# A change to a kernel

A Trainium2 kernel in raw Bass. Each change is traced through the code before it is run; then its result is given, and at the end why.

## The inputs

From the reference program:

~~~python
kernel_name = 'mk_hybrid_d1_jaxref_r4_9d0803'
~~~

The reference program's inputs, by name, type and shape:

~~~text
L0_attn_a_x: float32 [2, 2048, 256]
L0_attn_a_Wq: float32 [256, 256]
L0_attn_a_bq: float32 [256]
L0_attn_a_Wk: float32 [256, 64]
L0_attn_a_bk: float32 [64]
L0_attn_a_Wv: float32 [256, 64]
L0_attn_a_bv: float32 [64]
L0_attn_a_Wo: float32 [256, 256]
L0_attn_a_bo: float32 [256]
L0_attn_b_Wq: float32 [256, 256]
L0_attn_b_Wk: float32 [256, 256]
L0_attn_b_Wv: float32 [256, 256]
L0_attn_b_Wo: float32 [256, 256]
L0_attn_b_Wg1: float32 [256, 16]
L0_attn_b_Wg2: float32 [16, 256]
L0_attn_b_ln_w: float32 [256]
L0_attn_b_ln_b: float32 [256]
L0_ffn_cn_w1: float32 [256, 256]
L0_ffn_cn_b1: float32 [256]
L0_ffn_cn_w2: float32 [256, 128]
L0_ffn_cn_b2: float32 [128]
L0_ffn_cn_w3: float32 [128, 64]
L0_ffn_cn_b3: float32 [64]
L0_ffn_cn_w4: float32 [64, 1]
L0_ffn_cn_b4: float32 [1]
L0_ffn_gc_w1: float32 [256, 128]
L0_ffn_gc_b1: float32 [128]
L0_ffn_gc_w2: float32 [128, 64]
L0_ffn_gc_b2: float32 [64]
L0_ffn_gc_w3: float32 [64, 1]
L0_ffn_gc_b3: float32 [1]
L0_ffn_adaptive_range: float32 [1]
~~~

## The kernel

This version passes the check below. Parts that the changes do not touch are left out, as marked.

~~~python
from contextlib import ExitStack
import numpy as np
import concourse.bass as bass
from concourse import mybir
F32 = mybir.dt.float32
BF16 = mybir.dt.bfloat16
ACT = mybir.ActivationFunctionType
ALU = mybir.AluOpType
AX_X = mybir.AxisListType.X
P = 128
BATCH, SEQ, DIM = 2, 2048, 256
TOKENS = BATCH * SEQ
KT = DIM // P
CH = 512
NCH = TOKENS // CH
HEADS, KV_HEADS, HD = 16, 4, 16
GROUP = HEADS // KV_HEADS
KVD = KV_HEADS * HD
EPS = 1e-5
CPG = SEQ // CH
NKV = BATCH * KV_HEADS
STEPS = NKV * CPG
KTILES = SEQ // P
UNITS = KTILES * GROUP
QT = CH // P
KC = SEQ // CH
MAXU = GROUP * QT * KC
REDUCED = MAXU + 1
SWAPS = (MAXU // 2, MAXU // 2 + 2)
EARLY = (STEPS - KV_HEADS) * GROUP
HALF = P // 2
JP = GROUP // 2
# ... lines 33 to 40 stand in the diff
FN = CYCLES * NCH
AHEAD = 16
NEG = 2 * GROUP * QT
S_BANK, S_RING = 3, 4
GLOBAL_AT = (5, 9)
Y_LAG = 6
LAG = 3
TILES = TOKENS // P
TPB = SEQ // P
HPK = P // HD
def hybrid_block(nc, x, wq, bq, wk, bk, wv, bv, wo, bo, lq, lk, lv, lo, g1, g2, ln_w, ln_b,
                 c1, d1, c2, d2, c3, d3, c4, d4, e1, f1, e2, f2, e3, f3, ar,
                 ident_in, cos_in, sin_in, causal_in, head_in, diag_in, sign_in, out):
    with ExitStack() as ctx:
        def sb(name, shape, dt=F32):
            return ctx.enter_context(nc.sbuf_tensor(name, shape, dt))
        def sem(name):
            return ctx.enter_context(nc.semaphore(name))
        q_scr = nc.dram_tensor("q_scr", [STEPS, GROUP, 3, HD, CH], BF16, kind="Internal").ap()
        k_scr = nc.dram_tensor("k_scr", [NKV, 3, HD, SEQ], BF16, kind="Internal").ap()
        o_scr = nc.dram_tensor("o_scr", [STEPS, GROUP, 32, CH], F32, kind="Internal").ap()
        inv_scr = nc.dram_tensor("inv_scr", [STEPS * GROUP, CH], F32, kind="Internal").ap()
        ps = ctx.enter_context(nc.psum_tensor("ps", [P, 8, CH], F32))
        X = sb("X", [P, TILES, DIM])
        YT = sb("YT", [P, KT, TOKENS])
        ident = sb("ident", [P, P])
        wq_s = sb("wq_s", [P, KT, DIM])
        wkk_s = sb("wkk_s", [P, KT, 2 * KVD])
# ... lines 69 to 99 left out
        first_weights = [
            (wq_s[:], tiled(wq)),
            (wkk_s[:, :, 0:KVD], tiled(wk)), (wkk_s[:, :, KVD:2 * KVD], tiled(wk)), (wv_s[:], tiled(wv)),
# ... lines 103 to 106 left out
        weights = [
# ... lines 108 to 115 left out
            (last_c[0:64, 0:1], c4), (last_c[64:P, 0:1], c4), (e1_s[:], tiled(e1)), (e2_s[:], e2),
# ... lines 117 to 135 left out
        den = sb("den", [P, CH])
        den_last = sb("den_last", [P, (P - EARLY) * CH // P])
        o_sb = sb("o_sb", [P, 2, CH])
        mx = sb("mx", [P, 2, MAXU])
# ... lines 140 to 148 left out
        WORK = 13 * 1024
        work = sb("work", [P, WORK])
        at = [0]
        def take(*shape, dt=F32):
            n = int(np.prod(shape))
            words = n if dt == F32 else n // 2
            ap = work[:, at[0]:at[0] + words]
            at[0] += words
            assert at[0] <= WORK, at[0]
            if dt != F32:
                ap = ap.bitcast(dt)
            names = "abcd"[:len(shape)]
            return ap.rearrange(f"p ({' '.join(names)}) -> p {' '.join(names)}", **dict(zip(names, shape)))
        qkf_a = take(2, 3, CH)
# ... lines 163 to 175 stand in the diff
        vst = take(2, KTILES, 32)
        at[0] = max(at[0], projections_end, WORK - 2 * SEQ)
        ka, qa = take(2, SEQ, dt=BF16), take(2, JP, CH, dt=BF16)
        def prob(u):
            return YT[:, u % 8 // CPG, u % CPG * CH:(u % CPG + 1) * CH]
        at[0] = WORK - 2 * SEQ
        a_in, a_inv = take(2, KT, CH), take(2, KT, CH)
        at[0] = 0
        h1, h2, h3 = take(2, KT, CH), take(4, CH), take(2, CH)
        th, cs, tw = take(NCH, CH), take(2, CH), take(2, KT, CH)
        at[0] = 0
        y_st8 = take(2, KT, P)
        qk_a, qk_r = take(2, 2 * DIM), take(2, 2 * DIM)
        rt = take(4, 2 * HEADS, HD // 2)
        gate, v_x = take(2, DIM), take(2, HEADS, 32)
        k_t, q_t = take(2, KT, P), take(2, KT, P)
        q_x = take(2, KT, P)
        e_m = take(4, 2 * KT, P)
        s_x = take(KT, P)
        o_t = take(KT, P)
        o_r, o_n = take(2, DIM), take(2, DIM)
        on_t = take(2, KT, P)
# ... lines 198 to 205 left out
        names = """id_ld w0_ld w_ld consts cols c_dve n_bn n_mv n_ve n_rs n_xn n_t n_y n_bo
            p_mm p_act p_res p_mid p_low p_val v_ones kb_ones a_mm a_max
            nm_hi nm_low nm_t m_ld qk_mm exp_ok pv_mm o_ev v_st den_ld den_inv inv_st o_norm o_mm
            o_res w_gt w_ge w_gm w_gs f_csum f_sum f_g f_ga f_cb f_h1 f_a1 f_h2 f_a2 f_h3 f_a3 f_z f_th f_cs f_tw f_up f_out
            l_par l_vz l_ys l_qk l_vg l_silu l_v l_gate l_rt l_rope l_t l_kt l_qt l_qx l_e l_em
            l_o l_s l_sx l_oe l_ot l_r l_bn l_mv l_ve l_rs l_n l_y l_ye l_w l_x
            y_tr y_st """.split()
        S = {n: sem(n) for n in names}
        (id_ld, w0_ld, w_ld, consts, cols, c_dve, n_bn, n_mv, n_ve, n_rs, n_xn, n_t, n_y, n_bo,
         p_mm, p_act, p_res, p_mid, p_low, p_val, v_ones, kb_ones, a_mm, a_max,
         nm_hi, nm_low, nm_t, m_ld, qk_mm, exp_ok, pv_mm, o_ev, v_st, den_ld, den_inv, inv_st, o_norm, o_mm,
         o_res, w_gt, w_ge, w_gm, w_gs, f_csum, f_sum, f_g, f_ga, f_cb, f_h1, f_a1, f_h2, f_a2, f_h3, f_a3, f_z, f_th, f_cs, f_tw, f_up, f_out,
         l_par, l_vz, l_ys, l_qk, l_vg, l_silu, l_v, l_gate, l_rt, l_rope, l_t, l_kt, l_qt, l_qx, l_e, l_em,
         l_o, l_s, l_sx, l_oe, l_ot, l_r, l_bn, l_mv, l_ve, l_rs, l_n, l_y, l_ye, l_w, l_x,
# ... lines 220 to 226 stand in the diff
        def kv_of(s):
            return s // (CPG * KV_HEADS) * KV_HEADS + s % KV_HEADS
        bank_of, after_of = [], []
        oldest, used = [0, 1, 2], {b: b - 4 for b in range(3)}
        for x_ in range(MAXU):
            b_ = oldest[1 if x_ in SWAPS else 0]
            oldest = [o for o in oldest if o != b_] + [b_]
            bank_of.append(b_)
            after_of.append(used[b_] + 1)
# ... lines 236 to 251 stand in the diff
            return (7, 5)[h] if c == NCH - 1 else (2 * c + h) % 3
        def is_tile(m):
            return not isinstance(m, int) or 0 <= m < TILES
        def through_tiles(eng, visit):
            for n in range(4):
                visit(n, n % 2, n + 2)
            with eng.Fori(0, (TPB - 6) // 2) as i:
                visit(2 * i + 4, 0, 2 * i + 6)
                visit(2 * i + 5, 1, 2 * i + 7)
            for n in range(TPB - 2, TPB + 2):
                visit(n, n % 2, n + 2 - TPB)
            with eng.Fori(0, (TPB - 4) // 2) as i:
# ... lines 264 to 267 left out
        def wait(eng, s, value):
            if not isinstance(value, int) or value > 0:
                eng.wait_ge(s, value)
        block = ctx.enter_context(nc.Block())
        @block.sync
        def _(sp):
            xr = x.rearrange("b (c t p) f -> (b c) p t f", t=4, p=P)
            yr = out.rearrange("b (c t p) f -> (b c) p t f", t=4, p=P)
            sp.dma_start(ident[:], ident_in).then_inc(id_ld, 16)
            for c in range(NCH):
                sp.dma_start(X[:, tiles(c), :], xr[c]).then_inc(x_ld[c], 16)
                if c == 1:
                    for dst, src in first_weights:
# ... lines 281 to 295 stand in the diff
                        row = g * HALF + r * HD
                        sp.dma_start(qc[row:row + HD, p],
                                     q_scr[s, g:GROUP:2, q_part].rearrange("j d n -> d j n")).then_inc(done[p], 16)
                        sp.dma_start(kc[row:row + HD, p], k_scr[kv_of(s), k_part]).then_inc(done[p], 16)
            def load_scores(p, s):
                load_coarse(qb, kb, p, s, qb_ld)
                load_fine(p, s, qb_ld)
            def load_negated(p):
                for g in range(2):
                    for b in range(QT):
                        row, of = g * HALF + FINE, 32 * b + g * NEG // 2
                        sp.dma_start(qc[row:row + 2, p].rearrange("p j (t n) -> p (j t) n", n=P)[:, :, 32 * b:32 * b + 32],
                                     negt[of:of + NEG // 2, :]).then_inc(m_ld, 16)
# ... lines 309 to 335 stand in the diff
                    stored(sp, pt, c)
            def next_maxima(s, p):
                sp.wait_ge(nm_t, s + 2)
                load_negated(1 - p)
            def refill_max(s, p):
                sp.wait_ge(a_mm, MAXU * (s + 1))
                load_coarse(qa, ka, p, s + 2, qa_ld)
            def leave(s, p):
                sp.wait_ge(o_ev, s + 1)
                sp.dma_start(o_scr[s].rearrange("j r n -> (j r) n"), o_sb[:, p, :]).then_inc(o_st[p], 16)
            def refill(s, p):
                load_scores(p, s + 2)
            sp.wait_ge(nm_t, 1)
# ... lines 349 to 364 left out
            def load_sums(c):
                for kt in range(KT):
                    s = c * KV_HEADS + 2 * kt
                    sp.dma_start(a_in[:, c % 2, kt, :],
                                 o_scr[s:s + 2, :, 0:HD, :].rearrange("g j d n -> (g j) d n")).then_inc(o_ld[c % 2], 16)
            def load_inverses(c):
                for kt in range(KT):
                    r = (c * KV_HEADS + 2 * kt) * GROUP
                    sp.dma_start(a_inv[:, c % 2, kt, :],
                                 inv_scr[r:r + 2 * GROUP, :].rearrange("j (a n) -> j a n", a=1)
                                 .broadcast_to((2 * GROUP, HD, CH))).then_inc(o_ld[c % 2], 16)
# ... lines 376 to 399 left out
            sp.wait_ge(inv_st, 32)
            load_inverses(NCH - 1)
            for c in range(NCH):
                for h in range(2):
                    sp.wait_ge(f_out, 2 * (NCH + c) + h + 1)
                    sp.dma_start(yr[c][:, 2 * h:2 * h + 2], X[:, 4 * c + 2 * h:4 * c + 2 * h + 2, :]).then_inc(y_st, 16)
            sp.wait_ge(y_st, 16 * 2 * NCH)
        @block.tensor
        def _(pe):
            mm = pe.matmul
# ... lines 410 to 416 stand in the diff
                    pe.wait_ge(n_y, 2 * (g - 1) + kt + 1)
                for t in range(4):
                    m = pe.transpose(ps[:, turn_bank(st, c, kt), t * P:(t + 1) * P],
                                     xn[:, c % 2, t, kt * P:(kt + 1) * P], ident[:])
                m.then_inc(n_t, 1)
            def turn_chunk(st, c):
                pe.wait_ge(n_xn, st * NCH + c + 1)
# ... lines 424 to 455 stand in the diff
                g, kc_, qt, jp = x % 2, x // 2 % KC, x // 2 // KC % QT, x // 2 // KC // QT
                if x == 0:
                    pe.wait_ge(qa_ld[p], LOADED_MAX * (i + 1))
                wait(pe, a_max, REDUCED * s + after_of[x])
                rows = slice(g * HALF, g * HALF + COARSE)
                mm(ps[:, bank_of[x], :], qa[rows, p, jp, qt * P:(qt + 1) * P], ka[rows, p, kc_ * CH:(kc_ + 1) * CH],
                   start=True, stop=True).then_inc(a_mm, 1)
            def out_projection(c):
                if c == 0:
                    pe.wait_ge(a_max, REDUCED * STEPS - 1)
                    pe.wait_ge(w_ld, 16 * len(weights))
                if c == NCH - 1:
                    pe.wait_ge(w_gs, KT)
                    pe.wait_ge(n_y, 2 * (NCH + 5))
                pe.wait_ge(o_norm, c + 1)
                for h in range(2):
                    wait(pe, o_res, c - 1 + h)
                    for t in (2 * h, 2 * h + 1):
                        for kt in range(KT):
                            m = mm(ps[:, last_bank(c, h), (t % 2) * DIM:(t % 2 + 1) * DIM], a_in[:, c % 2, kt, t * P:(t + 1) * P],
                                   wo_s[:, kt, :], start=kt == 0, stop=kt == KT - 1)
                m.then_inc(o_mm, 1)
            def sums(s, p, t):
# ... lines 479 to 482 left out
                for j in range(GROUP):
                    m = mm(ps[32 * j:32 * j + 32, 7, :], vst[:, p, t, :], prob(GROUP * t + j),
                           start=t == 0, stop=t == KTILES - 1)
                m.then_inc(pv_mm, 1)
            def step(i, p, ahead, before=True):
                s = 2 * i + p
                def maxima(*those):
                    for x in those:
                        x += AHEAD
                        if x < MAXU and ahead >= 1:
                            max_mm(i + p, 1 - p, x)
                        if x >= MAXU and ahead >= 2:
                            max_mm(i + 1, p, x - MAXU)
                def scores(t, jp):
                    u = GROUP * t + 2 * jp
                    for g in range(2):
                        rows = slice(g * HALF, g * HALF + COARSE)
                        wait(pe, exp_ok, UNITS * s + u + g + 1 - S_RING)
                        mm(ps[:, S_BANK + (u + g) % S_RING, :], kb[rows, p, t * P:(t + 1) * P], qb[rows, p, jp, :],
# ... lines 502 to 504 left out
                    for g in range(2):
                        rows = slice(g * HALF, g * HALF + FINE_M)
                        mm(ps[:, S_BANK + (u + g) % S_RING, :], kc[rows, p, t * P:(t + 1) * P], qc[rows, p, jp, :],
                           start=False, stop=True).then_inc(qk_mm, 1)
                pe.wait_ge(qb_ld[p], LOADED * (i + 1))
                for t in range(KTILES):
                    maxima(4 * t, 4 * t + 1)
                    scores(t, 0)
                    scores(t, 1)
                    maxima(4 * t + 2, 4 * t + 3)
                    if ahead == 0 and t % 2 == 1 and t >= 3:
                        out_projection(t // 2 - 1)
                    if t >= 1:
                        sums(s, p, t - 1)
                    elif before:
                        sums(s - 1, 1 - p, KTILES - 1)
# ... lines 521 to 543 stand in the diff
            pe.wait_ge(p_act, 3 * NCH)
            pe.wait_ge(p_val, NCH)
            pe.wait_ge(kb_ones, 2)
            step(0, 0, 2, before=False)
            step(0, 1, 2)
            with pe.Fori(1, STEPS // 2 - 1) as i:
                step(i, 0, 2)
                step(i, 1, 2)
            step(STEPS // 2 - 1, 0, 1)
            step(STEPS // 2 - 1, 1, 0)
            sums(STEPS - 1, 1, KTILES - 1)
# ... lines 555 to 561 left out
            def gate_product():
                pe.wait_ge(w_ge, 1)
                for kt in range(KT):
                    m = mm(ps[:, 7, kt * DIM:(kt + 1) * DIM], g1_t[:, kt, :], g2_s[:], start=True, stop=True)
                m.then_inc(w_gm, 1)
            def feed_forward(k):
                base, pairs = k * FN, k * FN // 2
                def global_net(layer, b):
                    done = 6 * k + 3 * b + layer
                    wait(pe, f_ga, done)
                    if layer == 0:
                        pe.wait_ge(f_sum, 2 * k + b + 1)
                        for kt in range(KT):
                            m = mm(ps[:, 7, 0:1], e1_s[:, kt, :], gm[:, kt, b:b + 1], start=kt == 0, stop=kt == KT - 1)
                    if layer == 1:
                        m = mm(ps[0:64, 7, 0:1], e2_s[:], gh1[:, b:b + 1], start=True, stop=True)
                    if layer == 2:
                        m = mm(ps[:, 7, 0:1], e3_s[:], gh2[0:64, b:b + 1], start=True, stop=True)
                    m.then_inc(f_g, 1)
                def layers(n, pair, c, has):
                    if has(0):
                        if has(-NCH):
                            pe.wait_ge(f_up, base + n - NCH + 1)
                        else:
                            pe.wait_ge(n_y, 2 * ((2 * k + 1) * NCH + n + 1))
                        if has(-1):
                            pe.wait_ge(f_a1, base + n)
                        for mt in range(KT):
                            for kt in range(KT):
                                m = mm(ps[:, mt, :], c1_s[:, kt, mt * P:(mt + 1) * P], YT[:, kt, ch(c)],
                                       start=kt == 0, stop=kt == KT - 1)
                        m.then_inc(f_h1, 1)
                    if has(-1):
# ... lines 595 to 597 left out
                        for kt in range(KT):
                            m = mm(ps[:, 2, :], c2_s[:, kt, :], h1[:, (c - 1) % 2, kt, :], start=kt == 0, stop=kt == KT - 1)
                        m.then_inc(f_h2, 1)
                    if c % 2 == 1 and has(-3) and has(-2):
# ... lines 602 to 604 left out
                        for o in range(2):
                            m = mm(ps[64 * o:64 * o + 64, 3, :], c3_s[:], h2[:, (c - 3 + o) % 4, :], start=True, stop=True)
                        m.then_inc(f_h3, 1)
                    if c % 2 == 0 and has(-4) and has(-3):
                        pe.wait_ge(f_a3, pairs + pair - 1)
                        for o in range(2):
                            rows = slice(64 * o, 64 * o + 64)
                            m = mm(ps[:, 4 - o, :], c4_s[rows, :], h3[rows, (c // 2) % 2, :], start=True, stop=True)
                        m.then_inc(f_z, 1)
                st = 2 * k + 1
                turn_chunk(st, 0)
# ... lines 616 to 618 left out
                turn_chunk(st, 1)
                if k == 0:
                    gate_product()
                for n in range(FN + LAG):
# ... lines 623 to 628 left out
                    if n + 2 < NCH:
                        if k == 0 and n + 2 == 5:
                            pe.wait_ge(o_res, NCH)
                        turn_chunk(st, n + 2)
# ... lines 633 to 635 left out
                    if k == 0 and back >= 3:
                        turn_chunk(2, back - 3)
                for c in range(NCH + LAG - Y_LAG, NCH):
                    rejoin(k, c)
                    if k == 0:
                        turn_chunk(2, c - 3)
                if k == 0:
                    for c in range(NCH - 3, NCH):
                        turn_chunk(2, c)
            def rejoin(k, c):
                pe.wait_ge(f_up, (k + 1) * FN - NCH + c + 1)
                for h in range(2):
                    if c >= 1:
                        pe.wait_ge(f_out, 2 * (k * NCH + c - 1) + h + 1)
                    for t in (2 * h, 2 * h + 1):
                        for kt in range(KT):
                            tok = c * CH + t * P
                            m = pe.transpose(ps[:, 5 + h, (t % 2) * DIM + kt * P:(t % 2) * DIM + (kt + 1) * P],
                                             YT[:, kt, tok:tok + P], ident[:])
# ... lines 655 to 659 left out
            pe.wait_ge(n_y, 2 * 3 * NCH)
            def project_qk(n, p):
# ... lines 662 to 664 left out
                for kt in range(KT):
                    m = mm(ps[:, 0, :], y_st8[:, p, kt, :], lqk_s[:, kt, :], start=kt == 0, stop=kt == KT - 1)
                m.then_inc(l_qk, 1)
            def project_vg(n, p):
# ... lines 669 to 671 left out
                for kt in range(KT):
                    m = mm(ps[:, 1, :], y_st8[:, p, kt, :], lvg_s[:, kt, :], start=kt == 0, stop=kt == KT - 1)
# ... lines 674 to 680 left out
            def energy(n, p):
# ... lines 682 to 685 left out
                for kt in range(KT):
                    for i in range(4):
                        rows = slice(32 * i, 32 * i + 32)
                        m = mm(ps[:, 3 + i, kt * 2 * P:(kt + 1) * 2 * P], k_t[rows, p, kt, :], q_x[rows, :, kt, :],
# ... lines 690 to 692 left out
            def attend(n, p, first):
# ... lines 694 to 698 left out
                for kt in range(KT):
                    mm(ps[:, 7, kt * P:(kt + 1) * P], s_x[:, kt, :], q_t[:, p, kt, :],
                       start=kt == 0, stop=False, skip_group_check=True)
                pe.wait_ge(l_em, 4 * (n + 1))
                for kt in range(KT):
                    for a in range(2):
                        for i in range(4):
                            m = mm(ps[32 * i:32 * i + 32, 7, kt * P:(kt + 1) * P], v_x[:, p, kt * HPK + 2 * i + a, :],
                                   e_m[:, i, 2 * kt + a, :], start=False, stop=a == 1, skip_group_check=True)
                m.then_inc(l_o, 1)
                for kt in range(KT):
                    m = mm(ps[:, 2, kt * P:(kt + 1) * P], qk_r[:, p, DIM + kt * P:DIM + (kt + 1) * P],
# ... lines 711 to 725 left out
            def out_proj(n, p):
# ... lines 727 to 731 left out
                for kt in range(KT):
                    m = mm(ps[:, 1, 0:DIM], on_t[:, p, kt, :], lo_s[:, kt, :], start=kt == 0, stop=kt == KT - 1)
# ... lines 734 to 762 left out
        def _(act):
            fn = act.activation
            def put_row(st, c, kt):
                act.wait_ge(n_t, 2 * (st * NCH + c) + kt + 1)
                act.copy(YT[:, kt, ch(c)], ps[:, turn_bank(st, c, kt), :]).then_inc(n_y, 1)
            def put_rows(st, c):
                for kt in range(KT):
                    put_row(st, c, kt)
            def high(c, n):
                act.wait_ge(p_mm, 4 * c + n + 1)
# ... lines 773 to 811 stand in the diff
                    stored(act, pt, c)
            def collect(s, i, p):
                act.wait_ge(pv_mm, KTILES * (s + 1))
                wait(act, o_st[p], 16 * i)
                act.copy(o_sb[:, p, :], ps[:, 7, :]).then_inc(o_ev, 1)
            def step(i, p, before=True):
                s = 2 * i + p
                for t in range(KTILES):
                    for j in range(GROUP):
                        u = GROUP * t + j
# ... lines 822 to 825 left out
                    if t == 0 and before:
                        collect(s - 1, i - 1 + p, 1 - p)
            step(0, 0, before=False)
# ... lines 829 to 842 left out
            def feed_forward(k):
# ... lines 844 to 874 left out
                st = 2 * k + 1
                put_rows(st, 0)
                if k == 0:
                    gate_rows()
                put_rows(st, 1)
# ... lines 880 to 883 left out
                for n in range(FN + LAG):
# ... lines 885 to 888 left out
                    if n + 2 < NCH:
                        put_rows(st, n + 2)
                    back = n - (FN - NCH + Y_LAG)
                    if k == 0 and back >= 3:
                        put_rows(2, back - 3)
                if k == 0:
                    for c in range(LAG - Y_LAG + NCH - 3, NCH):
                        put_rows(2, c)
# ... lines 897 to 948 left out
        def _(dve):
# ... lines 950 to 952 left out
            def moments_of(st, c):
                g = st * NCH + c
                wait(dve, n_mv, g - 1)
                for t in range(4):
                    m = dve.bn_stats(bn6[:, c % 2, t], X[:, 4 * c + t, :])
                m.then_inc(n_bn, 1)
                dve.wait_ge(n_bn, g + 1)
                wait(dve, n_rs, g - NCH + 1)
                for t in range(4):
                    m = dve.bn_aggr(moments[:, c, t], bn6[:, c % 2, t])
                m.then_inc(n_mv, 1)
            def scaled(st, c):
                g = st * NCH + c
                dve.wait_ge(n_rs, g + 1)
                wait(dve, n_t, 2 * (g - 1))
                for t in range(4):
                    m = dve.tensor_scalar(xn[:, c % 2, t], X[:, 4 * c + t, :], moments[:, c, t, 0:1], root4[:, c, t:t + 1],
                                          ALU.subtract, ALU.mult)
                m.then_inc(n_xn, 1)
            def chunk_sum(k, v):
                dve.wait_ge(n_y, 2 * ((2 * k + 1) * NCH + v + 1))
                dve.tensor_reduce(gmc[:, :, v:v + 1], YT[:, :, ch(v)], AX_X, ALU.add).then_inc(f_csum, 1)
# ... lines 975 to 979 left out
                dve.tensor_scalar(cb[:, b:b + 1], gth[:, b:b + 1], coup[:, 3:4], coup[:, 2:3], ALU.mult, ALU.add).then_inc(f_cb, 1)
                dve.wait_ge(f_cb, 2 * k + b + 1)
            def put_values(c):
                b = c // CPG
                dve.wait_ge(p_mm, 4 * (c + 1))
                dve.tensor_tensor(vals[:, b * KV_HEADS:(b + 1) * KV_HEADS, 4 * (c % CPG):4 * (c % CPG) + 4, 0:HD]
                                  .rearrange("p g t d -> p t g d"),
                                  ps[:, value_bank(c), 0:4 * KVD].rearrange("p (t g d) -> p t g d", t=4, g=KV_HEADS),
                                  bv_s[:].rearrange("p (a g d) -> p a g d", a=1, g=KV_HEADS).broadcast_to((P, 4, KV_HEADS, HD)),
                                  ALU.add).then_inc(p_val, 1)
# ... lines 990 to 1011 stand in the diff
            dve.tensor_scalar(half_b[:, 0:1], bias[:, D4:D4 + 1], 0.5, None, ALU.mult)
            dve.tensor_scalar(half_b[:, 1:2], bias[:, F3:F3 + 1], 0.5, None, ALU.mult).then_inc(c_dve, 1)
            dve.tensor_tensor(coup[:, 0:1], bias[:, AR:AR + 1], bias[:, SG:SG + 1], ALU.mult).then_inc(c_dve, 1)
            dve.wait_ge(c_dve, 2)
            dve.tensor_scalar(coup[:, 1:2], coup[:, 0:1], 0.3, None, ALU.mult)
            dve.tensor_scalar(coup[:, 2:3], bias[:, SG:SG + 1], 0.1, None, ALU.mult)
            dve.tensor_scalar(coup[:, 3:4], coup[:, 0:1], 0.7, None, ALU.mult).then_inc(c_dve, 1)
            def row_maxima(s, p):
                dve.wait_ge(a_max, REDUCED * (s + 1) - 1)
                dve.tensor_reduce(mxq[:], mx[:, p].rearrange("p (a b) -> p a b", b=KC), AX_X, ALU.max).then_inc(a_max, 1)
            def negated_high(s, last=False):
                dve.wait_ge(a_max, REDUCED * (s + 1) + (0 if last else 1))
                wait(dve, nm_t, s)
                dve.tensor_scalar(negq[:].rearrange("p (g r a) -> p g r a", g=2, r=2)[:, :, 0, :],
                                  mxq[:].rearrange("p (g a) -> p g a", g=2), -1.0, None, ALU.mult).then_inc(nm_hi, 1)
            def negated_low(s):
                dve.wait_ge(nm_hi, s + 1)
                parts = negq[:].rearrange("p (g r a) -> p g r a", g=2, r=2)
                dve.scalar_tensor_tensor(out=parts[:, :, 1, :], in0=mxq[:].rearrange("p (g a) -> p g a", g=2), scalar=-1.0,
                                         in1=parts[:, :, 0, :], op0=ALU.mult, op1=ALU.subtract).then_inc(nm_low, 1)
            def negated_turn(s):
                dve.wait_ge(nm_low, s + 1)
                wait(dve, m_ld, 16 * 2 * QT * s)
                dve.transpose(negt[:], negq[:]).then_inc(nm_t, 1)
            def maxima(s, p, before=True):
                for x in range(MAXU):
# ... lines 1038 to 1047 stand in the diff
                        if x == 1:
                            negated_high(s - 1)
                        if x == 2:
                            negated_low(s - 1)
                        if x == 3:
                            negated_turn(s - 1)
            maxima(0, 0, before=False)
            maxima(1, 1)
            maxima(2, 0)
            maxima(3, 1)
            with dve.Fori(2, STEPS // 2) as i:
# ... lines 1059 to 1081 left out
            for c in range(NCH - 1):
                normalised(c)
                if c >= 1:
                    add_attention(c - 1)
                    moments_of(1, c - 1)
            add_attention(NCH - 2)
            moments_of(1, NCH - 2)
            for c in range(3):
                scaled(1, c)
            chunk_sum(0, 0)
            last_inverses()
            scaled(1, 3)
            chunk_sum(0, 1)
            scaled(1, 4)
            normalised(NCH - 1)
            chunk_sum(0, 2)
            scaled(1, 5)
# ... lines 1099 to 1101 left out
            moments_of(1, 7)
            scaled(1, 6)
            chunk_sum(0, 4)
            scaled(1, 7)
            def feed_forward(k):
                base = k * FN
                def update(n, c):
# ... lines 1109 to 1112 left out
                    dve.tensor_tensor(tw[:, p, 0, :], cs[:, p, :], YT[:, 1, ch(c)], ALU.mult)
                    dve.tensor_tensor(tw[:, p, 1, :], cs[:, p, :], YT[:, 0, ch(c)], ALU.mult).then_inc(f_tw, 1)
                    dve.wait_ge(f_tw, base + n + 1)
                    dve.tensor_tensor(YT[:, 0, ch(c)], YT[:, 0, ch(c)], tw[:, p, 0, :], ALU.add)
                    dve.tensor_tensor(YT[:, 1, ch(c)], YT[:, 1, ch(c)], tw[:, p, 1, :], ALU.subtract).then_inc(f_up, 1)
# ... lines 1118 to 1127 left out
                for c in range(NCH + 5):
# ... lines 1129 to 1132 left out
                    if k == 0 and 3 <= c < NCH + 3:
                        moments_of(2, c - 3)
                    if k == 0 and 4 <= c < NCH + 4:
                        scaled(2, c - 4)
# ... lines 1137 to 1148 left out
            def rope(n, p, t):
# ... lines 1150 to 1161 left out
                dve.tensor_tensor(ra, rt[:, 0], rt[:, 1], ALU.subtract)
# ... lines 1163 to 1189 left out
            def normalise(n, p):
                wait(dve, l_y, n - 1)
                dve.wait_ge(l_rs, n + 1)
                dve.tensor_scalar(o_n[:, p, :], o_r[:, p, :], mv[:, p, 0:1], rstd[:, p:p + 1],
                                  ALU.subtract, ALU.mult).then_inc(l_n, 1)
# ... lines 1195 to 1228 left out
            for c in range(NCH):
                moments_of(3, c)
                if c >= 1:
                    scaled(3, c - 1)
# ... lines 1233 to 1236 left out
            scaled(3, 7)
            feed_forward(1)
        @block.gpsimd
        def _(pool):
            def root(st, c):
                g = st * NCH + c
                pool.wait_ge(n_mv, g + 1)
                wait(pool, n_xn, g - NCH + 1)
                pool.tensor_tensor(var4[:, c], moments[:, c].rearrange("p t a -> p a t")[:, 1, :], eps4[:], ALU.add).then_inc(n_ve, 1)
                pool.wait_ge(n_ve, g + 1)
                pool.tensor_tensor(root4[:, c], var4[:, c], mhalf4[:], ALU.pow).then_inc(n_rs, 1)
            def add_bias(c):
                pool.wait_ge(n_xn, c + 1)
                pool.tensor_tensor(X[:, tiles(c), :], X[:, tiles(c), :],
                                   bo_s[:].rearrange("p (a n) -> p a n", a=1).broadcast_to((P, 4, DIM)), ALU.add).then_inc(n_bo, 1)
            def residue(c):
                pool.wait_ge(p_act, 3 * (c + 1))
# ... lines 1254 to 1270 stand in the diff
            pool.wait_ge(p_low, CPG)
            pool.memset(kc[FINE:FINE_M], 1.0).then_inc(kb_ones, 1)
            pool.memset(kc[HALF + FINE:HALF + FINE_M], 1.0).then_inc(kb_ones, 1)
            pool.wait_ge(kb_ones, 2)
            def values(s, p):
                wait(pool, pv_mm, KTILES * (s - 1))
                pool.tensor_copy(vst[:, p].rearrange("p t d -> p (t d)"),
                                 vals[:, kv_of(s)].rearrange("p t d -> p (t d)")).then_inc(v_st, 1)
# ... lines 1279 to 1288 stand in the diff
            pool.wait_ge(n_bo, NCH)
            with pool.Fori(1, STEPS // 2) as i:
                values(2 * i, 0)
                values(2 * i + 1, 1)
            for st in (1, 2):
                for c in range(NCH):
                    root(st, c)
            pool.wait_ge(n_y, 2 * 3 * NCH)
            def columns(n, p):
                wait(pool, l_vg, n - 1)
                pool.tensor_copy(y_st8[:, p], YT[:, :, bass.ds(n * P, P)]).then_inc(l_ys, 1)
# ... lines 1300 to 1317 left out
            for c in range(NCH):
                root(3, c)
# ... lines 1320 to 1337 left out
def lay_out(inputs):
    a = {n: np.ascontiguousarray(np.asarray(inputs[n])) for n in _INS}
    w = a["L0_attn_a_Wo"].reshape(GROUP, KV_HEADS, HD, DIM)
# ... lines 1341 to 1357 left out
~~~

## The check

Each version is built for the chip and then run in the instruction-level simulator with its race detector on. The run must end, and the outputs must be finite and agree with the reference within bounds. A version can fail by a data race, a semaphore race, a deadlock, NaN or inf, wrong values, a read of memory that it has not written, or a refusal by the build. The simulator fills memory that was never written with NaN and refuses most reads of bytes that still belong to an earlier tile.

## Change 1, to the kernel above

~~~diff
--- before.py
+++ after.py
@@ -33,8 +33,9 @@
 COARSE = 4 * HD
 FINE = 2 * HD
 FINE_M = FINE + 2
-STORED = 16 * (KT + 1)
-BLOCK = MAXU // CPG
+STORED = 16 * KT
+FREE = NCH - 2
+BLOCK = MAXU // (NCH - FREE)
 LOADED_MAX = 16 * 16
 LOADED = 16 * (16 + 8)
 CYCLES = 3
@@ -163,13 +164,11 @@
         part_a = take(2, 3, 3, CH, dt=BF16)
         projections_end = at[0]
         qkf_b = [take(3, CH), sb("qkf_b", [P, 3, CH])[:]]
-        at[0] = WORK - 1024
-        part_b = [take(3, CH, dt=BF16), sb("part_b", [P, 3, CH], BF16)[:],
-                  o_sb[:].rearrange("p a n -> p (a n)")[:, 0:3 * CH // 2].bitcast(BF16).rearrange("p (n c) -> p n c", n=3)]
+        part_b = sb("part_b", [P, 2, 3, 3, CH], BF16)
         def qkf(c):
             return qkf_a[:, c % 2] if c < CPG else qkf_b[c % 2]
         def part(c, pt):
-            return part_a[:, c % 2, pt] if c < CPG else part_b[pt]
+            return (part_a if c < CPG else part_b)[:, c % 2, pt]
         at[0] = 0
         kb, qb = take(2, SEQ, dt=BF16), take(2, JP, CH, dt=BF16)
         kc, qc = take(2, SEQ, dt=BF16), take(2, JP, CH, dt=BF16)
@@ -220,7 +219,7 @@
          y_tr, y_st, ) = [S[n] for n in names]
         qa_ld, qb_ld, o_st, o_ld = (
             [sem(f"{n}{p}") for p in range(2)] for n in ("qa_ld", "qb_ld", "o_st", "o_ld"))
-        p_st = [[sem(f"p_st{pt}{p}") for p in range(2)] for pt in range(3)]
+        p_st, k_st = ([[sem(f"{n}{pt}{p}") for p in range(4)] for pt in range(3)] for n in ("p_st", "k_st"))
         x_ld = [sem(f"x_ld{c}") for c in range(NCH)]
         def ch(c):
             return slice(c * CH, (c + 1) * CH)
@@ -236,16 +235,19 @@
             used[b_] = x_
         assert oldest == [0, 1, 2]
         def turn_bank(st, c, kt):
-            if st == 0 and c > CPG:
+            if st == 0 and c > FREE:
                 return 7
             return (4 + 2 * (c % 2) + kt, 5 + kt, 7, 5 + kt)[st]
         def qk_bank(c, n):
-            return n if c < CPG else 3 + n
+            return n if c < FREE else 3 + n
         def value_bank(c):
-            return 3 if c < CPG else 6
+            return 3 if c < FREE else 6
+        def buffer_of(c):
+            return c // CPG * 2 + c % 2
         def stored(eng, pt, c):
             if c >= 0:
-                eng.wait_ge(p_st[pt][c % 2], STORED * (c // 2 + 1))
+                eng.wait_ge(p_st[pt][buffer_of(c)], STORED * (c % CPG // 2 + 1))
+                eng.wait_ge(k_st[pt][buffer_of(c)], 16 * (c % CPG // 2 + 1))
         def tiles(c):
             return slice(4 * c, 4 * c + 4)
         def last_bank(c, h):
@@ -281,15 +283,22 @@
                         sp.dma_start(dst, src).then_inc(w0_ld, 16)
             for dst, src in weights:
                 sp.dma_start(dst, src).then_inc(w_ld, 16)
-            def load_coarse(q_dst, k_dst, p, s, done):
+            def load_queries(q_dst, p, s, done):
                 for g in range(2):
                     for r in range(2):
                         row = g * HALF + r * FINE
                         for jp in range(JP):
                             sp.dma_start(q_dst[row:row + FINE, p, jp],
                                          q_scr[s, 2 * jp + g, 0:2].rearrange("r d n -> (r d) n")).then_inc(done[p], 16)
+            def load_keys(k_dst, p, s, done):
+                for g in range(2):
+                    for r in range(2):
+                        row = g * HALF + r * FINE
                         for part_row in (row, row + HD):
                             sp.dma_start(k_dst[part_row:part_row + HD, p], k_scr[kv_of(s), r]).then_inc(done[p], 16)
+            def load_coarse(q_dst, k_dst, p, s, done):
+                load_queries(q_dst, p, s, done)
+                load_keys(k_dst, p, s, done)
             def load_fine(p, s, done):
                 for g in range(2):
                     for r, (q_part, k_part) in enumerate(((0, 2), (2, 0))):
@@ -309,27 +318,32 @@
             def store(c, pt, done):
                 b, c4 = c // CPG, c % CPG
                 sp.wait_ge(done, (3 if pt == 0 else 1) * (c + 1))
+                sp.dma_start(k_scr[b * KV_HEADS:(b + 1) * KV_HEADS, pt, :, ch(c4)],
+                             part(c, pt)[0:64, 2, :]).then_inc(k_st[pt][buffer_of(c)], 16)
                 for kt in range(KT):
                     s = c * KV_HEADS + 2 * kt
                     sp.dma_start(q_scr[s:s + 2, :, pt].rearrange("g j d n -> (g j) d n"),
-                                 part(c, pt)[:, kt, :]).then_inc(p_st[pt][c % 2], 16)
-                sp.dma_start(k_scr[b * KV_HEADS:(b + 1) * KV_HEADS, pt, :, ch(c4)],
-                             part(c, pt)[0:64, 2, :]).then_inc(p_st[pt][c % 2], 16)
+                                 part(c, pt)[:, kt, :]).then_inc(p_st[pt][buffer_of(c)], 16)
             for c in range(NCH):
                 store(c, 0, p_act)
                 store(c, 1, p_mid)
                 if c == CPG - 1:
                     for pt in range(2):
-                        stored(sp, pt, c - 1)
-                        stored(sp, pt, c)
-                    load_coarse(qa, ka, 0, 0, qa_ld)
+                        for p in range(2):
+                            sp.wait_ge(k_st[pt][p], 16 * CPG // 2)
+                    load_keys(ka, 0, 0, qa_ld)
                 store(c, 2, p_low)
-                if c == CPG - 1:
-                    load_coarse(qa, ka, 1, 1, qa_ld)
-                    stored(sp, 2, c - 1)
-                    stored(sp, 2, c)
+                if c == 0:
+                    stored(sp, 0, 0)
+                    stored(sp, 1, 0)
+                    for s in (0, 1):
+                        load_queries(qa, s, s, qa_ld)
+                if c == CPG:
+                    load_keys(ka, 1, 1, qa_ld)
+                    stored(sp, 2, CPG - 2)
+                    stored(sp, 2, CPG - 1)
                     load_scores(0, 0)
-                if c == CPG:
+                if c == NCH - 2:
                     load_scores(1, 1)
             for pt in range(3):
                 for c in (NCH - 2, NCH - 1):
@@ -410,7 +424,7 @@
             def turn_rows(st, c, kt):
                 g = st * NCH + c
                 if st == 0:
-                    wait(pe, n_y, 2 * c + kt if c > CPG else 2 * (c - 2) + kt + 1)
+                    wait(pe, n_y, 2 * c + kt if c > FREE else 2 * (c - 2) + kt + 1)
                 elif st == 2:
                     pe.wait_ge(n_y, 2 * g + kt)
                 elif c >= 1:
@@ -424,32 +438,36 @@
                 for kt in range(KT):
                     turn_rows(st, c, kt)
             pe.wait_ge(id_ld, 16)
-            def project_heads(c, n):
-                if n == 0:
-                    pe.wait_ge(n_y, 2 * (c + 1))
-                if c == CPG:
-                    pe.wait_ge(p_val, c)
-                wait(pe, p_act, 3 * (c - 1) + n + 1)
-                for kt in range(KT):
-                    w = wq_s[:, kt, n * P:(n + 1) * P] if n < KT else wkk_s[:, kt, :]
-                    m = mm(ps[:, qk_bank(c, n), :], w, YT[:, kt, ch(c)], start=kt == 0, stop=kt == KT - 1)
-                m.then_inc(p_mm, 1)
-            def project_values(c):
+            def project_heads(c, n, kt):
+                if kt == 0:
+                    if n == 0:
+                        pe.wait_ge(n_y, 2 * (c + 1))
+                    if c == FREE:
+                        pe.wait_ge(p_val, c)
+                    wait(pe, p_act, 3 * (c - 1) + n + 1)
+                w = wq_s[:, kt, n * P:(n + 1) * P] if n < KT else wkk_s[:, kt, :]
+                m = mm(ps[:, qk_bank(c, n), :], w, YT[:, kt, ch(c)], start=kt == 0, stop=kt == KT - 1)
+                if kt == KT - 1:
+                    m.then_inc(p_mm, 1)
+            def project_values(c, *those):
                 wait(pe, p_val, c)
-                for t in range(4):
+                for t in those:
                     for kt in range(KT):
                         tok = c * CH + t * P
                         m = mm(ps[:, value_bank(c), t * KVD:(t + 1) * KVD], YT[:, kt, tok:tok + P], wv_s[:, kt, :],
                                start=kt == 0, stop=kt == KT - 1)
-                m.then_inc(p_mm, 1)
+                if those[-1] == 3:
+                    m.then_inc(p_mm, 1)
             turn_chunk(0, 0)
-            turn_chunk(0, 1)
             pe.wait_ge(w0_ld, 16 * len(first_weights))
-            for c in range(CPG):
+            for c in range(FREE):
                 for n in range(3):
-                    project_heads(c, n)
-                project_values(c)
-                if c + 2 <= CPG:
+                    for kt in range(KT):
+                        project_heads(c, n, kt)
+                if c == 0:
+                    turn_chunk(0, 1)
+                project_values(c, 0, 1, 2, 3)
+                if c + 2 <= FREE:
                     turn_chunk(0, c + 2)
             def max_mm(i, p, x):
                 s = 2 * i + p
@@ -521,23 +539,25 @@
             def first_maxima(*those):
                 for x in those:
                     max_mm(0, 0, x)
-            pe.wait_ge(p_act, 3 * CPG)
-            for c in range(CPG, NCH):
-                x = BLOCK * (c - CPG)
-                first_maxima(*range(x, x + 4))
-                project_heads(c, 0)
-                first_maxima(*range(x + 4, x + 8))
-                project_heads(c, 1)
-                if c + 1 < NCH:
-                    pe.wait_ge(n_xn, c + 2)
-                    turn_rows(0, c + 1, 0)
-                first_maxima(*range(x + 8, x + 12))
-                project_heads(c, 2)
-                if c + 1 < NCH:
-                    turn_rows(0, c + 1, 1)
-                first_maxima(*range(x + 12, x + 14))
-                project_values(c)
-                first_maxima(*range(x + 14, x + 16))
+            pe.wait_ge(p_act, 3 * FREE)
+            for c in range(FREE, NCH):
+                x = BLOCK * (c - FREE)
+                for n in range(3):
+                    for kt in range(KT):
+                        first_maxima(x, x + 1)
+                        project_heads(c, n, kt)
+                        x += 2
+                    if n < KT and c + 1 < NCH:
+                        first_maxima(x, x + 1)
+                        if n == 0:
+                            pe.wait_ge(n_xn, c + 2)
+                        turn_rows(0, c + 1, n)
+                        x += 2
+                for t in (0, 2):
+                    first_maxima(x, x + 1)
+                    project_values(c, t, t + 1)
+                    x += 2
+                first_maxima(*range(x, BLOCK * (c - FREE + 1)))
             for x in range(AHEAD):
                 max_mm(0, 1, x)
             pe.wait_ge(n_y, 2 * NCH)
@@ -773,39 +793,30 @@
                 if n == 0:
                     if c not in (CPG, CPG + 1):
                         wait(act, p_low, c - 1)
-                    if c > CPG:
-                        act.wait_ge(p_res, c)
-                        stored(act, 0, c - 1)
-                    elif c < CPG:
                         stored(act, 0, c - 2)
                 b = bias[:, BQ + n:BQ + n + 1]
                 fn(qkf(c)[:, n, :], ps[:, qk_bank(c, n), :], ACT.Identity, bias=b)
                 fn(part(c, 0)[:, n, :], ps[:, qk_bank(c, n), :], ACT.Identity, bias=b).then_inc(p_act, 1)
             def middle(c):
                 act.wait_ge(p_res, c + 1)
-                if c > CPG:
-                    act.wait_ge(p_low, c)
-                    stored(act, 1, c - 1)
-                elif c < CPG:
+                if c not in (CPG, CPG + 1):
                     stored(act, 1, c - 2)
                 act.copy(part(c, 1), qkf(c)).then_inc(p_mid, 1)
             put_rows(0, 0)
-            put_rows(0, 1)
             act.wait_ge(w0_ld, 16 * len(first_weights))
-            for c in range(CPG):
+            for c in range(FREE):
                 for n in range(3):
                     high(c, n)
-                if c + 2 <= CPG:
+                if c == 0:
+                    put_rows(0, 1)
+                middle(c)
+                if c + 2 <= FREE:
                     put_rows(0, c + 2)
-                middle(c)
-            for c in range(CPG, NCH):
-                high(c, 0)
-                high(c, 1)
-                if c + 1 < NCH:
-                    put_row(0, c + 1, 0)
-                high(c, 2)
-                if c + 1 < NCH:
-                    put_row(0, c + 1, 1)
+            for c in range(FREE, NCH):
+                for n in range(3):
+                    high(c, n)
+                    if n < KT and c + 1 < NCH:
+                        put_row(0, c + 1, n)
                 middle(c)
             for pt in range(3):
                 for c in (NCH - 2, NCH - 1):
@@ -990,22 +1001,29 @@
             def residue(c):
                 dve.wait_ge(p_act, 3 * (c + 1))
                 dve.tensor_tensor(qkf(c), qkf(c), part(c, 0), ALU.subtract).then_inc(p_res, 1)
+            def low(c):
+                dve.wait_ge(p_mid, c + 1)
+                if c not in (CPG, CPG + 1):
+                    stored(dve, 2, c - 2)
+                dve.tensor_tensor(part(c, 2), qkf(c), part(c, 1), ALU.subtract).then_inc(p_low, 1)
             dve.wait_ge(v_ones, 1)
             for c in range(2):
                 dve.wait_ge(x_ld[c], 16)
                 moments_of(0, c)
+            for c in range(2):
                 scaled(0, c)
             dve.wait_ge(x_ld[2], 16)
             moments_of(0, 2)
             dve.wait_ge(w0_ld, 16 * len(first_weights))
-            for c in range(CPG):
-                scaled(0, c + 2)
+            for c in range(FREE):
                 residue(c)
                 put_values(c)
-                for ahead in (2 * c + 3, 2 * c + 4):
-                    if ahead < NCH:
-                        dve.wait_ge(x_ld[ahead], 16)
-                        moments_of(0, ahead)
+                if c + 2 < NCH:
+                    scaled(0, c + 2)
+                if c + 3 < NCH:
+                    dve.wait_ge(x_ld[c + 3], 16)
+                    moments_of(0, c + 3)
+                low(c)
             dve.wait_ge(w_ld, 16 * len(weights))
             dve.tensor_copy(c4_s[:], last_c[:, 0:1].broadcast_to((P, P))).then_inc(cols, 1)
             dve.tensor_copy(e3_s[:], last_c[0:64, 1:2].broadcast_to((64, P))).then_inc(cols, 1)
@@ -1038,10 +1056,8 @@
                     at_ = (x % 2 * JP * QT + x // 2 // KC) * KC + x // 2 % KC
                     dve.wait_ge(a_mm, MAXU * s + x + 1)
                     dve.tensor_reduce(mx[:, p, at_:at_ + 1], ps[:, bank_of[x], :], AX_X, ALU.max).then_inc(a_max, 1)
-                    if not before and x % BLOCK == 3 and CPG + 2 + x // BLOCK < NCH:
-                        scaled(0, CPG + 2 + x // BLOCK)
-                    if not before and x % BLOCK == BLOCK - 1:
-                        put_values(CPG + x // BLOCK)
+                    if not before and x % BLOCK == 20:
+                        put_values(FREE + x // BLOCK)
                     if before:
                         if x == 0:
                             row_maxima(s - 1, 1 - p)
@@ -1254,17 +1270,12 @@
                 pool.tensor_tensor(qkf(c), qkf(c), part(c, 0), ALU.subtract).then_inc(p_res, 1)
             def low(c):
                 pool.wait_ge(p_mid, c + 1)
-                if c != CPG:
-                    stored(pool, 2, c - 1 if c > CPG else c - 2)
+                stored(pool, 2, c - 2)
                 pool.tensor_tensor(part(c, 2), qkf(c), part(c, 1), ALU.subtract).then_inc(p_low, 1)
             pool.wait_ge(consts, 2)
-            for c in range(3):
+            for c in range(NCH):
                 root(0, c)
-            for c in range(CPG):
-                for ahead in (2 * c + 3, 2 * c + 4):
-                    if ahead < NCH:
-                        root(0, ahead)
-                low(c)
+            pool.wait_ge(n_rs, NCH)
             for pt in range(3):
                 for c in (CPG - 2, CPG - 1):
                     stored(pool, pt, c)
@@ -1279,10 +1290,11 @@
             pool.wait_ge(p_val, CPG)
             values(0, 0)
             values(1, 1)
-            for c in range(CPG, NCH):
+            for c in range(FREE, NCH):
                 residue(c)
                 low(c)
             pool.wait_ge(w_ld, 16 * len(weights))
+            pool.wait_ge(nm_t, 1)
             for c in range(NCH):
                 add_bias(c)
             pool.wait_ge(p_val, NCH)
~~~

### Trace

**Step 1. The hunks in order.**
- Constants: STORED goes from 48 to 32, FREE = 6, BLOCK = 64 // 2 = 32.
- Buffers: `part_b` becomes an SBUF tensor [P,2,3,3,CH] BF16, 18432 B per partition. The work-tail, `sb` and `o_sb` pieces are gone.
- Semaphores: `p_st` and `k_st` are 3 × 4 each, indexed by `buffer_of(c)`.
- Banks: the threshold for `turn_bank`, `qk_bank` and `value_bank` moves from 4 to 6.
- SP: loads split into queries and keys; the key store goes first; `load_scores(0, 0)` moves to c == 4 and `load_scores(1, 1)` to c == 6.
- PE: projections are split by kt and t, and six chunks run before the maxima.
- ACT: new order of `middle` and `put_rows`; `stored` waits look back by two chunks.
- DVE: gains `low` for c < 6; `put_values` moves to x % 32 == 20.
- Pool: roots first, `residue` and `low` only for c = 6 and 7, plus a wait on `nm_t`.

**Step 2. Prologue on PE, DVE and ACT.** Can c = 0 deadlock? PE turns chunk 0, projects its heads, and turns chunk 1, which needs `n_xn` 2; DVE's second prelude loop supplies it. DVE `residue(0)` needs `p_act` 3 and `put_values(0)` needs `p_mm` 4. Then `scaled(0, 2)` needs `n_t` 2, and `low(0)` needs `p_mid` 1. ACT runs `put_rows(0, 1)` and then `middle(0)` on `p_res` 1, so `low(0)` is released. ACT's `put_rows(0, 2)` needs PE's turn of chunk 2, which needs `n_xn` 3, already issued before `low(0)`. At c = 5, DVE runs `scaled(0, 7)` with `n_t` 12, and chunk 5 was turned at c = 3. The cycle is broken everywhere.

**Step 3. PSUM banks at the seam.** Chunk 6 is turned into banks 4 and 5, and `project_heads(6, 0, 0)` waits `n_y` 14, so both are evacuated before bank 4 is written. Bank 3 held values of chunk 5; `if c == FREE: pe.wait_ge(p_val, c)` waits for 6. Values of chunk 6 go to bank 6, whose last reader was the copy of chunk 5 (`n_y` 12). Chunk 7 turns in bank 7 on `n_y` 14 and 15. Maxima use banks 0 to 2 after `p_act` 18. An accumulation opened in bank 3 is only interleaved with other banks, so its has_written bits survive.

**Step 4. Maxima count.** For c = 6: six pairs, two turn pairs and two value pairs use x = 0..19, then 20..31. DVE's `put_values(6)` follows x = 20, whose matmul follows the value projection. For c = 7: 32..43, then 44..47, then 48..63; `put_values(7)` comes at x = 52. `project_values(7)` needs `p_val` 7, given after x = 20. All 64 are issued.

**Step 5. Counts shared by two engines.** `p_low` is raised by DVE up to 6, then by Pool. Can Pool's increment come before DVE's `low(5)`? Pool `low(6)` needs `p_mid` 7, thus `p_act` 21, thus the chunk 6 head projections. The first of those finishes after `max_mm` x = 3, which waits `a_max` 1, raised by DVE after `low(5)` in a strict FIFO. `p_res` is ordered by ACT's `middle(5)`. No semaphore race.

**Step 6. Store semaphores.** Buffers 0 and 1 count only chunks 0..3. `stored(act, 0, 0)` needs 32 and comes before ACT produces chunk 2, so chunk 2's increments cannot fill it. `low(2)` on DVE is alike. Chunks 4 and 5 have new buffers 2 and 3; chunk 6 waits `stored` for chunk 4 and `p_low` 5 before reuse of `qkf_b[0]` and `part_b`. This closes.

**Step 7. The early loads' sources.** `load_queries(qa, s, s)` for s = 0, 1 reads chunk 0, parts 0 and 1, after `stored(sp, 0, 0)` and `stored(sp, 1, 0)`. Keys need four chunks: `k_st[pt][p]` ≥ 32 covers them. `qa_ld[p]` totals 8 + 8 DMAs = 256 = LOADED_MAX. Sources are sound.

**Step 8. What `load_scores(0, 0)` overwrites.** Work offsets in words: `qkf_a` 0..3071, `part_a` 3072..7679, each buffer 2304. Buffer 0: part 0 at 3072..3839, part 1 at 3840..4607. Buffer 1: part 0 at 5376..6143. Over them: `kb` 0..2047, `qb` 2048..3071, `kc[:, 0]` 3072..4095, `qc[:, 0]` 5120..5631. So `load_fine(0, 0)` writes rows 0..31 and 64..95 of `kc[:, 0]` on top of chunk 2's parts 0 and 1, and `qc[:, 0]` on top of chunk 3's part 0, plane 0. Those are sources of `sp.dma_start(q_scr[...], part(c, pt)[:, kt, :])`.

**Step 9. Who waits for those stores?** The old SP code ran `stored` for parts 0 and 1 of chunks 2 and 3. Now it waits `k_st` only for parts 0 and 1, and `stored(sp, 2, ...)` for part 2. The key stores have their own semaphore, so they say nothing of `p_st[0]` and `p_st[1]` reaching 64. Is there an indirect order? SP's `store(4, 2)` waits `p_low` 5, but `low(4)` is now on DVE and waits nothing of the kind; ACT skips `stored` at c = 4 and 5. Only Pool waits for all of them, and at c = 4 SP takes nothing from Pool after that wait.

**Step 10. Does the SP queue order it?** The part 2 stores were issued later on the same queue. The Trainium skill's DMA page says completion is not FIFO per issuing engine and that the order a kernel author has is the DMA's own completion semaphore. It also says a later descriptor's completion on one SDMA engine's queue means earlier ones there have finished reading, so on silicon the awaited part 2 stores may cover this in practice. A detector working from semaphores sees a read and an overlapping write with no edge; one crediting the queue would not.

**Step 11. Other overlays.** `load_scores(1, 1)` comes at c == 6, after `p_low` 7 from Pool `low(6)`, which follows Pool's `stored` waits for chunks 2 and 3. Closed. Pool's memset of `kc` and `values(0, 0)` follow the same waits. `kb` and `qb` over `qkf_a` follow `low(3)` through `stored(sp, 2, 3)`.

**Step 12. Space and bias.** SBUF grows by 18432 − 3072 = 15360 B; the total cannot be formed, since many allocations are left out. Pool's wait on `nm_t` 1 depends on DVE's `maxima(1, 1)` at x = 3, which needs PE maxima issued before the steps, and nothing later from Pool. No cycle.

**Step 13. Weighing.** Banks, counts, queues and values hold. The one open place is `load_scores(0, 0)` writing `kc` and `qc` over `part_a` while the query stores of parts 0 and 1 of chunks 2 and 3 have no completion wait on SP. A data race report is the likeliest result; the doubt is whether queue order is credited. A space refusal ranks behind.

Verdict before the run: it fails with a data race (chance of passing: 36 in 100).

### Result

The version passed the check. It also gave the right result on a Trainium2 chip.

## Why change 1 passed

A near version failed with a data race:

~~~text
RaceCondition: Serialization hazard (Pool instruction with Q7 core 2 writing SBUF partitions 32-47 then Pool instruction with Q7 core 0 writing SBUF partitions 32-47): the earlier instruction is Pool instruction #21 and engine Pool is only synchronized with Pool instructions through #20 when the current instruction issues; two Q7 cores both reading, or both writing, the same 16 SBUF partitions at the same time can corrupt data and hang the Pool engine (seen on trn2 hardware). Make the Pool engine wait for the earlier instruction's completion before it issues the current one.
Earlier instruction:
[cut]
~~~

From that version to this one:

~~~diff
--- before.py
+++ after.py
@@ -1276,4 +1276,5 @@
             for c in range(NCH):
                 root(0, c)
+            pool.wait_ge(n_rs, NCH)
             for pt in range(3):
                 for c in (CPG - 2, CPG - 1):
~~~

The likeliest break is on Pool. `low` for the early chunks moves to DVE, so `pool.wait_ge(p_low, CPG)` no longer waits on Pool's own work. Through DVE's `scaled(0, 5)` it reaches only `n_rs` 6, while `root(0, 7)` is Pool's last compute before `pool.memset(kc[FINE:FINE_M], 1.0)`. The memset starts at partition 32, so its core 0 writes 32-47; a root on all partitions writes those with core 2. The near version's message names exactly these cores. Its #21 is likely the last `ALU.pow`, and #20 the add already covered by `pool.wait_ge(n_ve, g + 1)`. `pool.wait_ge(n_rs, NCH)` waits for that pow. The rule comes from the message. In the kernel before the change, Pool's own `low(3)` followed every root and raised the awaited `p_low`.

`load_scores(0, 0)` overwrites sources of part 0 and 1 query stores. `stored(sp, 2, CPG - 1)` awaits later, same-shaped SP stores. The DMA page says a later completion on one SDMA engine's queue guarantees that earlier reads there finished, which suffices for a write after a read. That the checker credits this is inferred from the pass.

The trace in hindsight. Step 13 went wrong. Step 9 is right that SP has no direct completion wait for those query stores, and step 10 stated the deciding rule, that earlier descriptors "have finished reading", and left open whether the detector credits the queue. The stores of parts 0, 1 and 2 have the same shape and issuing queue, so they should use the same engines. Step 13 still ranked this as the likeliest failure; the passing version has the overlap and no race was reported.

Step 1 omitted `pool.wait_ge(n_rs, NCH)`, and step 11 closed the memset on "the same waits", which concern stores and not Pool's roots. Comparing `root(0, 7)` with the memset's start partition 32 would have shown both the hazard and its guard. The bank and maxima counts recheck correctly.

To carry over. When work moves off Pool, check whether waits on its semaphore also ordered Pool against itself, especially before an operand with another start partition. For a DMA overwriting earlier DMA sources, test whether an awaited later DMA on the same queue and engines covers the reads.
